# A change to a kernel

A Trainium2 kernel in Tile. Each change is traced through the code before it is run; then its result is given, and at the end why.

## The inputs

From the reference program:

~~~python
kernel_name = 'mk_gnn_resnorm_d2_gnn_r8_7fda78'
def setup_inputs(seed: int=0):
    np.random.seed(seed)
    _w = jnp.asarray
    def _rec_inputs():
        import jax
        import jax.numpy as jnp
        _gk = jax.random.key(seed)
        x = -0.0002117 + 1 * jax.random.normal(jax.random.fold_in(_gk, 1), (12500, 256), jnp.float32)
        src = jax.random.randint(jax.random.fold_in(_gk, 2), (200000,), 0, 12500, jnp.int32)
        dst = jax.random.randint(jax.random.fold_in(_gk, 3), (200000,), 0, 12500, jnp.int32)
        _o = jnp.argsort(dst, stable=True)
        src = src[_o]
        dst = dst[_o]
        return (x, src, dst)
    x, src, dst = _rec_inputs()
    def _L0_gnn_setup():
        import jax, jax.numpy as jnp
        import numpy as np
        N_NODES = 12500
        N_EDGES = 200000
        D = 256
        def _sage_layer(x, src, dst, inv_deg, W_self, W_neigh, b):
            agg = jax.ops.segment_sum(x[src], dst, num_segments=N_NODES)
            mean = agg * inv_deg[:, None]
            return x @ W_self + mean @ W_neigh + b
        key = jax.random.key(seed)
        ks = jax.random.split(key, 16)
        inp = {'features': jax.random.normal(ks[0], (N_NODES, D), dtype=jnp.float32), 'src': jax.random.randint(ks[1], (N_EDGES,), 0, N_NODES, dtype=jnp.int32), 'dst': jax.random.randint(ks[2], (N_EDGES,), 0, N_NODES, dtype=jnp.int32)}
        scale = 1.0 / np.sqrt(D)
        for i in range(3):
            inp[f'W{i}_self'] = jax.random.normal(ks[3 + 4 * i], (D, D), dtype=jnp.float32) * scale
            inp[f'W{i}_neigh'] = jax.random.normal(ks[4 + 4 * i], (D, D), dtype=jnp.float32) * scale
            inp[f'b{i}'] = jnp.zeros((D,), dtype=jnp.float32)
        return inp
    _L0_gnn_all = _L0_gnn_setup()
    _L0_gnn_in = {k: v for k, v in _L0_gnn_all.items() if k in ('W0_self', 'W0_neigh', 'b0', 'W1_self', 'W1_neigh', 'b1', 'W2_self', 'W2_neigh', 'b2')}
    del _L0_gnn_all
    def _L1_gnn_setup():
        import jax, jax.numpy as jnp
        import numpy as np
        N, D_DIM, K, R = (12500, 256, 4, 16)
        E_RAND = 200000
        ETA, LAM, C = (0.5, 0.1, 0.5)
        key = jax.random.key(seed)
        k1, k2, k3, k4 = jax.random.split(key, 4)
        Z = jax.random.normal(k1, (N, D_DIM), jnp.float32)
        U = jax.random.normal(k2, (K, D_DIM, R), jnp.float32) / np.float32(np.sqrt(D_DIM))
        Dmat = jax.random.normal(k3, (D_DIM, D_DIM), jnp.float32) / np.float32(np.sqrt(D_DIM))
        head_w = jnp.ones((K,), jnp.float32) / K
        rnd = jax.random.randint(k4, (2, E_RAND), 0, N)
        loops = jnp.stack([jnp.arange(N), jnp.arange(N)])
        edge_index = jnp.concatenate([rnd, loops], axis=1)
        return {'Z': Z, 'U': U, 'Dmat': Dmat, 'head_w': head_w, 'edge_index': edge_index}
    _L1_gnn_all = _L1_gnn_setup()
    _L1_gnn_in = {k: v for k, v in _L1_gnn_all.items() if k in ('U', 'Dmat', 'head_w')}
    del _L1_gnn_all
    return {'x': x, 'src': src, 'dst': dst, 'L0_gnn_W0_self': _L0_gnn_in['W0_self'], 'L0_gnn_W0_neigh': _L0_gnn_in['W0_neigh'], 'L0_gnn_b0': _L0_gnn_in['b0'], 'L0_gnn_W1_self': _L0_gnn_in['W1_self'], 'L0_gnn_W1_neigh': _L0_gnn_in['W1_neigh'], 'L0_gnn_b1': _L0_gnn_in['b1'], 'L0_gnn_W2_self': _L0_gnn_in['W2_self'], 'L0_gnn_W2_neigh': _L0_gnn_in['W2_neigh'], 'L0_gnn_b2': _L0_gnn_in['b2'], 'L1_gnn_U': _L1_gnn_in['U'], 'L1_gnn_Dmat': _L1_gnn_in['Dmat'], 'L1_gnn_head_w': _L1_gnn_in['head_w']}
~~~

## The kernel

This version passes the check below. Parts that the changes do not touch are left out, as marked.

~~~python
from contextlib import ExitStack
import concourse.bass as bass
import concourse.tile as tile
from concourse import mybir
from concourse.bass import ds
from concourse.masks import make_identity
from concourse._compat import with_exitstack
F32 = mybir.dt.float32
F32R = mybir.dt.float32r
BF16 = mybir.dt.bfloat16
I32 = mybir.dt.int32
U8 = mybir.dt.uint8
AF = mybir.ActivationFunctionType
OP = mybir.AluOpType
AX = mybir.AxisListType
PSUM = bass.MemoryType.PSUM
DRAM = bass.MemoryType.DRAM
SP = mybir.EngineType.SP
P = 128
NB = 125
TE = 125
GT = 14
GE = P * GT
XW = 264
PAD = 20000
# ... lines 26 to 37 stand in the diff
def tile_gnn_resnorm(
    ctx: ExitStack,
    tc: tile.TileContext,
    x: bass.AP,
    src: bass.AP,
    dst: bass.AP,
    w_self,
# ... lines 45 to 50 left out
):
    nc = tc.nc
    N, D = x.shape
    E = src.shape[0]
    K, _, R = u.shape
    KR = K * R
    DC = D // P
    NBLK = N // NB
    NG = -(-E // GE)
    L = len(w_self)
    AW = KR + K
    N0 = N - ND * P
    NQ = -(-N // P)
    NP = NQ * P
# ... lines 65 to 71 stand in the diff
    hs_d = [dram.tile([NP, 2 * D], F32, name=f"hs{l}_d") for l in range(L)]
    cnt_d = dram.tile([P, ND, NQ * P], U8, name="cnt_d")
    ends_d = dram.tile([N + P, 1], F32, name="ends_d")
    z_d = dram.tile([N, 2 * D], F32, name="z_d")
    zu_d = dram.tile([N, KR], F32, name="zu_d")
    rel_d = dram.tile([NG * GT, P], F32, name="rel_d")
# ... lines 78 to 86 stand in the diff
                   allow_small_or_imprecise_dtypes=True)
    npidx = const.tile([P, 1], F32, name="npidx")
    nc.vector.tensor_scalar_mul(npidx, pidx, -1.0)
    ones = const.tile([P, P], F32, name="ones")
    nc.vector.memset(ones, 1.0)
    eps_t = const.tile([P, 1], F32, name="eps_t")
    nc.vector.memset(eps_t, EPS)
    shrink = const.tile([P, 1], F32, name="shrink")
    nc.vector.memset(shrink, -0.05)
    def load_w(pool, ap, name, bufs=1):
# ... lines 97 to 99 left out
    def load_sage(pool, l):
        b = pool.tile([P, D], F32, name="b", bufs=2)
        nc.scalar.dma_start(b, bias[l][None, :].to_broadcast([P, D]))
        return load_w(pool, w_self[l], "ws", 2), load_w(pool, w_neigh[l], "wn", 2), b
    srcI = const.tile([P, NG, GT], I32, name="srcI")
    rel = const.tile([P, NG, GT], F32, name="rel")
    delta = const.tile([P, NG], F32, name="delta")
    starts = const.tile([1, NG], I32, name="starts")
    srel = const.tile([P, NGS, GT], F32, name="srel")
    sdelta = const.tile([P, NGS], F32, name="sdelta")
    sstarts = const.tile([1, NGS], I32, name="sstarts")
    mrel = const.tile([P, NM, GT], F32, name="mrel")
    mstarts = const.tile([1, NM], I32, name="mstarts")
    flag = const.tile([1, 1], I32, name="flag")
    calm = const.tile([1, 1], I32, name="calm")
    gz = const.tile([P, DC, D], F32, name="gz")
    gu = const.tile([KR, D], F32, name="gu")
    hmask = const.tile([KR, K], F32, name="hmask")
    with tc.tile_pool(name="prep", bufs=1) as prep, \
            tc.tile_pool(name="prep_ps", bufs=2, space=PSUM) as pps:
        dstI = prep.tile([P, NG, GT], I32, name="dstI")
        nc.vector.memset(dstI[:, NG - 1], PAD)
        nc.vector.memset(srcI[:, NG - 1], 0)
        last = (NG - 1) * GE
        full, rest = divmod(E - last, GT)
        EC = E // TE
        dall = prep.tile([TE, EC + SL], I32, name="dall")
        nc.vector.memset(dall[:, EC:], PAD)
        for t, ap, q in ((dstI, dst, nc.sync), (srcI, src, nc.scalar)):
            q.dma_start(t[:, :NG - 1], ap[:last].rearrange("(g p j) -> p g j", p=P, j=GT))
            q.dma_start(t[:full, NG - 1], ap[last:last + full * GT].rearrange("(p j) -> p j", j=GT))
            if rest:
                q.dma_start(t[full:full + 1, NG - 1, :rest], ap[E - rest:][None, :])
        nc.sync.dma_start(dall[:, :EC], dst.rearrange("(p j) -> p j", p=TE))
# ... lines 134 to 141 stand in the diff
        nc.vector.reduce_sum(vsum, viol, axis=AX.X)
        brow = prep.tile([1, NG], F32, name="brow")
        nc.vector.tensor_scalar(brow, dstI[0:1, :, 0], float(N - P), 0.0, op0=OP.min, op1=OP.max)
        nc.vector.memset(brow[:, 0:1], 0.0)
        nc.vector.tensor_copy(starts, brow)
        pb = pps.tile([P, NG], F32, name="pb", bufs=1)
        nc.tensor.matmul(pb, ones[0:1, :], brow, start=True, stop=True)
        base = prep.tile([P, NG], F32, name="base")
        nc.vector.tensor_copy(base, pb)
        nc.vector.memset(delta[:, 0:1], 0.0)
        nc.vector.tensor_sub(delta[:, 1:], base[:, 1:], base[:, :NG - 1])
        nc.vector.tensor_tensor(rel, dstI, base.unsqueeze(2).to_broadcast([P, NG, GT]), op=OP.subtract)
        srow = prep.tile([1, NGS], F32, name="srow")
        nc.vector.tensor_scalar_min(srow, brow[:, :NGS], float(N0 - P))
        nc.vector.tensor_copy(sstarts, srow)
        pb2 = pps.tile([P, NGS], F32, name="pb", bufs=1)
        nc.tensor.matmul(pb2, ones[0:1, :], srow, start=True, stop=True)
        sbase = prep.tile([P, NGS], F32, name="sbase")
        nc.vector.tensor_copy(sbase, pb2)
        nc.vector.memset(sdelta[:, 0:1], 0.0)
        nc.vector.tensor_sub(sdelta[:, 1:], sbase[:, 1:], sbase[:, :NGS - 1])
        nc.vector.tensor_tensor(srel, dstI[:, :NGS], sbase.unsqueeze(2).to_broadcast([P, NGS, GT]), op=OP.subtract)
        nc.vector.tensor_copy(mstarts, dstI[0:1, GD:, 0])
        mrow = prep.tile([1, NM], F32, name="mrow")
        nc.vector.tensor_copy(mrow, mstarts)
        pb3 = pps.tile([P, NM], F32, name="pb", bufs=1)
        nc.tensor.matmul(pb3, ones[0:1, :], mrow, start=True, stop=True)
        mbase = prep.tile([P, NM], F32, name="mbase")
# ... lines 170 to 179 stand in the diff
        gap = prep.tile([P, NG], F32, name="gap")
        nc.vector.tensor_scalar(gap, delta, float(P), None, op0=OP.is_gt)
        nc.vector.reduce_sum(bad[:, 1:2], gap, axis=AX.X)
        nc.vector.tensor_scalar(bad[:, 2:3], base[:, NG - 1:], float(N - P), None, op0=OP.is_lt)
        bads = prep.tile([P, 1], F32, name="bads")
# ... lines 185 to 191 stand in the diff
        uall = const.tile([P, DC, K, R], F32, name="uall")
        for c in range(DC):
            nc.scalar.dma_start(uall[:, c], u[:, c * P:(c + 1) * P, :].rearrange("k p r -> p k r"))
        hw = prep.tile([KR, K], F32, name="hw")
        nc.scalar.dma_start(hw, head_w[None, :].to_broadcast([KR, K]))
        gram = prep.tile([P, DC, D], F32, name="gram")
        for c in range(DC):
            pt = pps.tile([P, D], F32, name="pt")
            for j in range(DC):
                nc.tensor.matmul(pt, dm[:, j, c * P:(c + 1) * P], dm[:, j], start=j == 0, stop=j == DC - 1)
            nc.vector.tensor_copy(gram[:, c], pt)
        g1 = prep.tile([P, DC, D], F32, name="g1")
        for c in range(DC):
            pt = pps.tile([P, D], F32, name="pt")
            for k in range(DC):
                nc.tensor.matmul(pt, gram[:, k, c * P:(c + 1) * P], dm[:, k], start=k == 0, stop=k == DC - 1)
            nc.vector.tensor_sub(g1[:, c], dm[:, c], pt)
            nc.vector.tensor_scalar_mul(g1[:, c], g1[:, c], 0.5)
            nc.vector.tensor_add(g1[:, c, c * P:(c + 1) * P], g1[:, c, c * P:(c + 1) * P], ident)
        nc.vector.tensor_scalar_mul(gz, g1, 0.5)
        ptu = pps.tile([P, D], F32, name="pt")
# ... lines 213 to 215 left out
        hv = prep.tile([KR, K], F32, name="hv")
        nc.gpsimd.iota(hv, pattern=[[-R, K]], base=0, channel_multiplier=1,
                       allow_small_or_imprecise_dtypes=True)
        hge = prep.tile([KR, K], F32, name="hge")
        nc.vector.tensor_scalar(hge, hv, 0.0, None, op0=OP.is_ge)
        nc.vector.scalar_tensor_tensor(hmask, hv, float(R), hge, op0=OP.is_lt, op1=OP.mult)
        hmx = prep.tile([KR, 1], F32, name="hmx")
        nc.vector.tensor_reduce(hmx, hw, axis=AX.X, op=OP.max, negate=True)
        hex_ = prep.tile([KR, K], F32, name="hex_")
        nc.scalar.activation(hex_, hw, AF.Exp, bias=hmx)
        hsum = prep.tile([KR, 1], F32, name="hsum")
        nc.vector.reduce_sum(hsum, hex_, axis=AX.X)
        hrec = prep.tile([KR, 1], F32, name="hrec")
        nc.vector.reciprocal(hrec, hsum)
        hsel = prep.tile([KR, K], F32, name="hsel")
        hrow = prep.tile([KR, 1], F32, name="hrow")
        nc.vector.tensor_mul(hsel, hex_, hmask)
        nc.vector.reduce_sum(hrow, hsel, axis=AX.X)
        nc.vector.tensor_mul(hrow, hrow, hrec)
        nc.vector.tensor_scalar(gu, ptu[:KR, :], hrow, 0.5, op0=OP.mult, op1=OP.mult)
    def layernorm(wk, y, o):
        n = y.shape[0]
# ... lines 238 to 243 left out
        nc.vector.reciprocal(rs, rs)
        return nc.vector.tensor_scalar(o, y, mv[:, 0:1], rs, op0=OP.subtract, op1=OP.mult)
    def sage_own(wk, ps, wts, h, alone):
        n = h.shape[0]
        pt = ps.tile([P, 2, DC, n], F32, name="pT")
# ... lines 249 to 252 left out
        po = ps.tile([n, D], F32, name="pO")
# ... lines 254 to 264 left out
    def sage_post(wk, ps, l, wts, h, agg, inv, hn, xb):
        n = h.shape[0]
        pt, hT, po = sage_own(wk, ps, wts, h, False)
        mean = wk.tile([n, D], F32, name="mean")
        nc.scalar.activation(mean, agg, AF.Copy, scale=inv)
# ... lines 270 to 275 left out
    def project(wk, ps, zz, zu):
        n = zz.shape[0]
        pt = ps.tile([P, DC, n], F32, name="pT")
        for c in range(DC):
            nc.tensor.transpose(pt[:, c], zz[:, c * P:(c + 1) * P], ident[:n, :n])
        zT = wk.tile([P, DC, n], F32, name="zT")
        nc.vector.tensor_copy(zT, pt)
        pz = ps.tile([n, KR + D], F32, name="pT")
# ... lines 284 to 288 left out
        nc.scalar.activation(zz[:, D:], pz[:, KR:], AF.Copy)
        return nc.vector.tensor_copy(zu, pz[:, :KR])
    def attention_post(wk, ps, zz, acc, eps=1e-16, op=OP.add):
        n = zz.shape[0]
        den = wk.tile([n, K], F32, name="den")
        nc.vector.tensor_scalar(den, acc[:, KR:AW], eps, None, op0=op)
        nc.vector.reciprocal(den, den)
        ag = wk.tile([n, KR], F32, name="ag")
        nc.vector.tensor_mul(ag.rearrange("p (k r) -> p k r", r=R),
                             acc[:, :KR].rearrange("p (k r) -> p k r", r=R),
                             den.unsqueeze(2).to_broadcast([n, K, R]))
        pa = ps.tile([P, n], F32, name="pT")
        nc.tensor.transpose(pa[:KR], ag, ident[:n, :n])
        agT = wk.tile([KR, n], F32, name="agT")
        nc.scalar.activation(agT, pa[:KR], AF.Copy)
        pg = ps.tile([n, D], F32, name="pO")
# ... lines 305 to 310 left out
    def gather(dst_ap, table, idx):
        return nc.gpsimd.indirect_dma_start(
            out=dst_ap, out_offset=None, in_=table,
            in_offset=bass.IndirectOffsetOnAxis(ap=idx, axis=0))
    DATA = mybir.DependencyReason.DATA
    AFTER = mybir.DependencyInfo(mybir.DependencyClass.NoSync, DATA)
    DONE = mybir.DependencyInfo(mybir.DependencyClass.Sync, DATA)
    loads = [None]
    def group_rows(g, prior, how, first_of=starts):
        ins, (first,) = nc.values_load_multi_w_load_instructions(
            first_of[0:1, g:g + 1], engines=[SP], min_val=0, max_val=N - 1 if first_of is mstarts else N - P,
            skip_runtime_bounds_check_because="starts is held within 0 and N - P where it is made, mstarts has nodes")
        if prior is not None:
            for i in ins:
                tc.add_manual_dep(i.ins, prior.ins.name, how, reason="short-lived registers")
        return ds(first, P)
    def load_rows(t, table, g, first_of=starts):
        loads[0] = nc.sync.dma_start(t, table[group_rows(g, loads[0], AFTER, first_of), :])
    def store_rows(table, t, g, made, first_of=starts):
        nc.sync.dma_start(table[group_rows(g, made, DONE, first_of), :], t)
    def after(first, then):
        tc.add_manual_dep(then.ins, first.ins.name, AFTER, reason="the order of the work")
    steps = const.tile([P, P], F32, name="steps")
    nc.vector.tensor_scalar(steps, iota, -1.0, pidx, op0=OP.mult, op1=OP.add)
    def group_consts(cps, n=P):
        c = cps.tile([P, n], F32, name="gconst")
# ... lines 337 to 343 stand in the diff
    def carry(wk, pa, d, before):
        sh = wk.tile([P, P], F32, name="sh")
        nc.vector.tensor_scalar(sh, steps, d, None, op0=OP.is_equal)
        return nc.tensor.matmul(pa, sh, before, start=False, stop=True)
    def fast_sage():
        with ExitStack() as fx:
            wp = fx.enter_context(tc.tile_pool(name="sage_w", bufs=1))
            wk = fx.enter_context(tc.tile_pool(name="sage", bufs=2))
            cps = fx.enter_context(tc.tile_pool(name="sage_c", bufs=1, space=PSUM))
            ps = fx.enter_context(tc.tile_pool(name="sage_ps", bufs=1, space=PSUM))
            wts = [load_sage(wp, l) for l in range(2)]
            inv = wp.tile([P, NGS], F32, name="inv")
            invd = wp.tile([P, ND], F32, name="invd")
            top = wp.tile([P, K], F32, name="top")
# ... lines 358 to 364 stand in the diff
                m = min(P, NG * GT - a)
                pr = ps.tile([P, P], F32, name="pT")
                nc.tensor.transpose(pr[:m], rows2[:, a:a + m], ident)
                rt = wk.tile([P, P], F32, name="rt")
                nc.scalar.activation(rt[:m], pr[:m], AF.Copy)
                nc.sync.dma_start(rel_d[a:a + m, :], rt[:m])
            hq = [t.rearrange("(b p) c -> p b c", p=P) for t in hs_d]
            def clear(pool):
                zf = pool.tile([NP - N, 2 * D], F32, name="keys")
                nc.vector.memset(zf, 0.0)
                for t in hs_d:
                    nc.scalar.dma_start(t[N:, :], zf)
            def split(pool, psum, xt, hs):
                n, w = xt.shape[0], xt.shape[1]
                nc.scalar.activation(hs[:, 0], xt, AF.Copy)
                ph = psum.tile([n, w], F32, name="pc", bufs=2)
                nc.scalar.activation(ph, hs[:, 0].bitcast(F32), AF.Copy)
                return nc.vector.tensor_tensor(hs[:, 1], xt, ph, op=OP.subtract)
            def split_x(pool, psum, a, m):
                xt = wk.tile([P, D], F32, name="xb")
                nc.sync.dma_start(xt[:m], x[a:a + m, :])
                hs = pool.tile([P, 2, D], F32R, name="hs")
                split(pool, psum, xt[:m], hs[:m])
# ... lines 388 to 399 stand in the diff
                nc.sync.dma_start(invd, ends_d[N0:N, :].rearrange("(d p) o -> p (d o)", p=P))
# ... lines 401 to 481 stand in the diff
                    nc.scalar.activation(hs[:, :D], po, AF.Relu)
                    hf = hs.bitcast(F32)
                    made = nc.vector.scalar_tensor_tensor(hs[:, D:], po, 0.0, hf[:, :D],
                                                          op0=OP.max, op1=OP.subtract)
                    put(hs_d[l + 1], hf, made)
                    return
                zu = wk.tile([P, KR], F32, name="zu")
                made = project(wk, ps, hn, zu)
                put(zu_d, zu, made)
                put(z_d, hn, made)
# ... lines 492 to 494 left out
                nc.vector.reduce_sum(nrm, sq.rearrange("p (k r) -> p k r", r=R), axis=AX.X)
                nc.vector.tensor_max(top, top, nrm)
            def sweeps(l, dk, dps):
                table = x if l == 0 else hd[l - 1]
                sg = SG if l else SG0
                sc = sg * P
                cq = cnt_d.rearrange("p k (b d) -> p k b d", d=P)
                for k0 in range(0, ND, sg):
                    assert len(whole) >= k0 + sg
                    px = [[dps.tile([P, 512], F32, name=f"px{f}{i}") for i in range(sc // 512)] for f in range(DC)]
                    for b in range(NQ):
                        if b % CB == 0:
                            c8 = dk.tile([P, sg, CB, P], U8, name="c8", bufs=3)
                            nc.sync.dma_start(c8, cq[:, k0:k0 + sg, b:b + CB])
                        if b % ZB == 0:
                            hz = dk.tile([P, ZB, 2 * D], F32, name="hz", bufs=3)
                            nc.sync.dma_start(hz, hq[l][:, b:b + ZB])
                        c32 = dk.tile([P, sc], F32R, name="c32", bufs=3)
                        nc.scalar.activation(c32.rearrange("p (k d) -> p k d", d=P), c8[:, :, b % CB], AF.Copy)
                        made = []
                        for f in range(DC):
                            for part in range(2):
                                a = part * D + f * P
                                for i in range(sc // 512):
                                    made.append(nc.tensor.matmul(
# ... lines 520 to 525 stand in the diff
                        for i in range(sc // 512):
                            nc.scalar.activation(aggT[:, f, i * 512:(i + 1) * 512], px[f][i], AF.Copy)
                    for d in range(sg):
                        at = N0 + (k0 + d) * P
                        rows = slice(at, at + P)
                        hb = wk.tile([P, D], F32, name="hb", bufs=3)
                        nc.sync.dma_start(hb, table[rows, :])
                        xb = None
                        if l == L - 1:
                            xb = wk.tile([P, D], F32, name="xb")
                            nc.sync.dma_start(xb, x[rows, :])
                        _, _, po = sage_own(wk, ps, wts[l], hb, True)
                        pn = ps.tile([P, D], F32, name="pO")
                        for c in range(DC):
                            nc.tensor.matmul(pn, aggT[:, c, d * P:(d + 1) * P], wts[l][1][:, c],
                                             start=c == 0, stop=c == DC - 1)
                        own = wk.tile([P, D], F32, name="own")
                        nc.scalar.activation(own, po, AF.Copy)
                        nc.vector.scalar_tensor_tensor(pn, pn, invd[:, k0 + d:k0 + d + 1], own,
                                                       op0=OP.mult, op1=OP.add)
                        hn = wk.tile([P, D if l < L - 1 else 2 * D], F32, name="hn")
                        sage_end(wk, l, wts[l], pn, hn[:, :D], xb)
                        def put(t, tile_, made):
                            nc.sync.dma_start(t[rows, :], tile_)
                        if l < L - 1:
                            put(hd[l], hn, None)
                        finish(l, hn, pn, put)
                        yield []
# ... lines 554 to 567 stand in the diff
                before, last = None, None
                if l and l + 1 < L:
                    wts.append(load_sage(wp, l + 1))
                with ExitStack() as lx:
                    done, formed, counted = 0, 0, 0
                    dk = lx.enter_context(tc.tile_pool(name="dense", bufs=2))
                    dps = lx.enter_context(tc.tile_pool(name="dense_ps", bufs=1, space=PSUM))
                    steps_ = sweeps(l, dk, dps)
# ... lines 576 to 582 stand in the diff
                        load_rows(hb, table, g, sstarts)
                        xb = None
                        if l == L - 1:
                            xb = wk.tile([P, D], F32, name="xb")
                            load_rows(xb, x, g, sstarts)
                        oh = onehot(wk, nodes, srel[:, g])
                        xg = wk.tile([P, GT, XW], F32, name="xg", bufs=3)
                        if l == 0:
                            nc.vector.memset(xg[:, :, D:W], 1.0)
                        for j in range(GT):
                            i = gather(xg[:, j, :D], table, srcI[:, g, j:j + 1])
                            if last is not None:
                                after(last, i)
                            last = i
                        pa = ps.tile([P, D + 1], F32, name="pA")
                        for j in range(GT):
                            end = nc.tensor.matmul(pa[:, :W], oh[:, j], xg[:, j, :W],
                                                   start=j == 0, stop=g == 0 and j == GT - 1)
                        if g:
                            end = carry(wk, pa[:, :W], sdelta[:, g:g + 1], before[:, :W])
                        if l == 0:
                            deg = wk.tile([P, 1], F32, name="deg")
                            nc.vector.tensor_scalar_max(deg, pa[:, D:], 1.0)
                            nc.vector.reciprocal(inv[:, g:g + 1], deg)
                        hn = wk.tile([P, D if l < L - 1 else 2 * D], F32, name="hn")
                        made, po = sage_post(wk, ps, l, wts[l], hb, pa[:, :D], inv[:, g:g + 1], hn[:, :D], xb)
                        before = wk.tile([P, D + 1], F32, name="agg")
                        nc.scalar.activation(before[:, :W], pa[:, :W], AF.Copy)
                        if l < L - 1:
# ... lines 612 to 618 stand in the diff
                                    if counted == NM:
                                        inv_degrees(tk)
                            for _ in range(13):
# ... lines 622 to 639 stand in the diff
            pt = ps.tile([1, P], F32, name="pT")
            nc.tensor.transpose(pt, t1, ident)
            t2 = wp.tile([1, 1], F32, name="t2")
            nc.vector.reduce_max(t2, pt, axis=AX.X)
            nc.vector.tensor_scalar(calm, t2, SMAX, None, op0=OP.is_le)
    def fast_attention():
        loads[0] = None
        H = GT // 2
        with tc.tile_pool(name="att", bufs=2) as wk, \
                tc.tile_pool(name="att_c", bufs=1, space=PSUM) as cps, \
                tc.tile_pool(name="att_ps", bufs=2, space=PSUM) as ps:
            nodes = group_consts(cps)
            before = None
            for g in range(NG):
# ... lines 654 to 657 left out
                ohT = wk.tile([P, GT, P], F32, name="ohT", bufs=3)
                nc.sync.dma_start(ohT.rearrange("p j e -> p (j e)"),
                                  rel_d[g * GT:(g + 1) * GT, :].rearrange("j e -> (j e)")[None, :]
                                  .to_broadcast([P, GT * P]))
                zs = wk.tile([P, GT, KR], F32, name="zs", bufs=4)
                for j in range(GT):
                    gather(zs[:, j], zu_d, srcI[:, g, j:j + 1])
                oh = onehot(wk, nodes, rel[:, g])
                nc.scalar.activation(ohT, ohT, AF.Abs, bias=npidx)
                nc.scalar.activation(ohT, ohT, AF.Relu, scale=-1.0, bias=1.0)
                w = wk.tile([P, GT, AW], F32, name="w")
                for a in (0, H):
# ... lines 670 to 675 left out
                    nc.vector.reduce_sum(lg, wz.rearrange("p t (k r) -> p t k r", r=R), axis=AX.X)
                    nc.scalar.activation(wp, lg, AF.Exp, scale=0.25)
                    pe = ps.tile([P, H, K], F32, name="pE", bufs=1)
                    nc.scalar.activation(pe, wp, AF.Copy)
                    nc.vector.tensor_mul(wz.rearrange("p t (k r) -> p t k r", r=R),
                                         zg.rearrange("p t (k r) -> p t k r", r=R),
                                         pe.unsqueeze(3).to_broadcast([P, H, K, R]))
                pa = ps.tile([P, D], F32, name="pO")
                for j in range(GT):
                    nc.tensor.matmul(pa[:, :AW], oh[:, j], w[:, j],
                                     start=j == 0, stop=g == 0 and j == GT - 1)
# ... lines 687 to 689 left out
                nc.scalar.activation(acc, pa[:, :AW], AF.Copy)
                before = acc
                o, made = attention_post(wk, ps, zb, acc, 1e-30, OP.max)
                store_rows(out, o, g, made)
    NTE = E // TE
    agg_d = dram.tile([N + TE, D + 1], F32, name="agg_d")
    max_d = dram.tile([N + TE, K], F32, name="max_d")
    acc_d = dram.tile([N + TE, AW], F32, name="acc_d")
    tril = const.tile([TE, TE], F32, name="tril")
    nc.vector.tensor_scalar(tril, iota[:TE, :TE], pidx[:TE], None, op0=OP.is_lt)
    def fill(table, width, value):
        with tc.tile_pool(name="fill", bufs=1) as wk:
# ... lines 702 to 711 left out
    def same(wk, ps, di):
        df = wk.tile([TE, 1], F32, name="df")
        nc.vector.tensor_copy(df, di)
        pt = ps.tile([TE, TE], F32, name="pS")
        nc.tensor.transpose(pt, df.to_broadcast([TE, TE]), ident[:TE, :TE])
        s = wk.tile([TE, TE], F32, name="s")
        nc.vector.tensor_scalar(s, pt, df, None, op0=OP.is_equal)
# ... lines 719 to 721 left out
        nc.vector.reduce_max(dup, low, axis=AX.X)
        spare = wk.tile([TE, 1], F32, name="spare")
        nc.vector.scalar_tensor_tensor(spare, pidx[:TE], float(N), df, op0=OP.add, op1=OP.subtract)
        at = wk.tile([TE, 1], I32, name="at")
        nc.vector.scalar_tensor_tensor(at, spare, dup, df, op0=OP.mult, op1=OP.add)
# ... lines 727 to 741 left out
    def general_sage():
        for l in range(L):
            table = x if l == 0 else hd[l - 1]
            fill(agg_d, D + 1, 0.0)
            with tc.tile_pool(name="ge", bufs=1) as wk, tc.tile_pool(name="ge_ps", bufs=1, space=PSUM) as ps:
                with tc.For_i(0, NTE, 1) as i:
# ... lines 748 to 753 left out
                    s, at = same(wk, ps, di)
# ... lines 755 to 759 left out
            with tc.tile_pool(name="gn", bufs=1) as wk, tc.tile_pool(name="gn_ps", bufs=1, space=PSUM) as ps:
                wts = load_sage(wk, l)
                with tc.For_i(0, NBLK, 1) as i:
                    rows = ds(i * NB, NB)
# ... lines 764 to 771 left out
                    iv = wk.tile([NB, 1], F32, name="iv")
# ... lines 773 to 784 left out
    def general_attention():
        fill(max_d, K, -BIG)
        with tc.tile_pool(name="gm", bufs=1) as wk, tc.tile_pool(name="gm_ps", bufs=1, space=PSUM) as ps:
            with tc.For_i(0, NTE, 1) as i:
                si, di = edges(wk, i)
                _, lg = logits(wk, si, di)
                cur = wk.tile([TE, K], F32, name="cur")
                gather(cur, max_d, di[:, :1])
                s, at = same(wk, ps, di)
# ... lines 794 to 805 left out
        with tc.tile_pool(name="gs", bufs=1) as wk, tc.tile_pool(name="gs_ps", bufs=1, space=PSUM) as ps:
            with tc.For_i(0, NTE, 1) as i:
# ... lines 808 to 813 left out
                s, at = same(wk, ps, di)
# ... lines 815 to 825 left out
        with tc.tile_pool(name="go", bufs=1) as wk, tc.tile_pool(name="go_ps", bufs=1, space=PSUM) as ps:
            with tc.For_i(0, NBLK, 1) as i:
                rows = ds(i * NB, NB)
# ... lines 829 to 832 left out
                o, _ = attention_post(wk, ps, zb, ab)
                nc.sync.dma_start(out[rows, :], o)
    ok = nc.values_load(flag[0:1, 0:1], min_val=0, max_val=1)
# ... lines 836 to 869 left out
~~~

## The check

Each version is built for the chip and then run in the instruction-level simulator with its race detector on. The run must end, and the outputs must be finite and agree with the reference within bounds. A version can fail by a data race, a semaphore race, a deadlock, NaN or inf, wrong values, a read of memory that it has not written, or a refusal by the build. The simulator fills memory that was never written with NaN and refuses most reads of bytes that still belong to an earlier tile. Tile gives a tile its slot at its first write; tiles of one tag take their slots in the order in which the code first writes them, while other ready work may be reordered; a deadlock over slots is found when the kernel is built.

## Change 1, to the kernel above

~~~diff
--- before.py
+++ after.py
@@ -26,12 +26,13 @@
 BIG = 1.0e30
 ND = 32
 SG0, SG = 4, 8
-SL = 64
+NC = 4
+SL = 128
 SLACK = 704
 ZB = 2
 CB = 7
-NC = 4
-CP = 8
+CP = 4
+LAG = 7
 SMAX = 240.0
 EPS = 1e-5
 @with_exitstack
@@ -65,7 +66,9 @@
     NGS = -(-(E * N0 // N + SLACK) // GE)
     GD = (E * N0 // N - SLACK) // GE
     NM = NG - GD
-    assert NQ % CB == 0 and NQ % ZB == 0 and NC * NQ <= 512 and NGS < NG and ND % SG == 0 and SG % SG0 == 0
+    NU = ND // SG0
+    part_groups = [min(NM, -(-(E * (N0 + (u + 1) * SG0 * P) // N + SLACK - GD * GE) // GE)) for u in range(NU)]
+    assert NQ % CB == 0 and NQ % ZB == 0 and NC * NQ < 512 and N0 % NC == 0 and SL == P == SG0 * P // NC and NGS < NG and ND % SG == 0 and SG % SG0 == 0
     assert N % NB == 0 and E % TE == 0 and D == 2 * P and KR == 64 and N + P < PAD and L > 1
     dram = ctx.enter_context(tc.tile_pool(name="dram", bufs=1, space=DRAM))
     hd = [dram.tile([N, D], F32, name=f"h{l}_d") for l in range(L - 1)]
@@ -78,9 +81,9 @@
     const = ctx.enter_context(tc.tile_pool(name="const", bufs=1))
     ident = const.tile([P, P], F32, name="ident")
     make_identity(nc, ident)
-    longer = const.tile([P, 2 * P], F32, name="longer")
+    longer = const.tile([P, 512], F32, name="longer")
     iota = longer[:, :P]
-    nc.gpsimd.iota(longer, pattern=[[1, 2 * P]], base=0, channel_multiplier=0,
+    nc.gpsimd.iota(longer, pattern=[[1, 512]], base=0, channel_multiplier=0,
                    allow_small_or_imprecise_dtypes=True)
     pidx = const.tile([P, 1], F32, name="pidx")
     nc.gpsimd.iota(pidx, pattern=[[0, 1]], base=0, channel_multiplier=1,
@@ -134,8 +137,10 @@
         nc.sync.dma_start(dall[:TE - 1, EC:], bass.AP(dst.tensor, EC, [[EC, TE - 1], [1, SL]]))
         viol = prep.tile([TE, EC], F32, name="viol")
         nc.vector.tensor_tensor(viol, dall[:, :EC], dall[:, 1:EC + 1], op=OP.is_gt)
+        four = prep.tile([TE, EC + SL], I32, name="four")
+        nc.vector.tensor_scalar(four, dall, 2, None, op0=OP.logical_shift_right)
         many = prep.tile([TE, EC], F32, name="many")
-        nc.vector.tensor_tensor(many, dall[:, :EC], dall[:, SL:], op=OP.is_equal)
+        nc.vector.tensor_tensor(many, four[:, :EC], four[:, SL:], op=OP.is_equal)
         nc.vector.scalar_tensor_tensor(many, dall[:, :EC], float(N0), many, op0=OP.is_ge, op1=OP.mult)
         nc.vector.tensor_add(viol, viol, many)
         vsum = prep.tile([TE, 1], F32, name="vsum")
@@ -170,10 +175,16 @@
         nc.vector.tensor_copy(mbase, pb3)
         nc.vector.tensor_tensor(mrel, dstI[:, GD:], mbase.unsqueeze(2).to_broadcast([P, NM, GT]), op=OP.subtract)
         bad = prep.tile([P, 3], F32, name="bad")
-        outs = prep.tile([1, 2], F32, name="outs")
-        nc.vector.tensor_scalar(outs[:, 0:1], dstI[0:1, NGS:NGS + 1, 0], float(N0), None, op0=OP.is_lt)
-        nc.vector.tensor_scalar(outs[:, 1:2], mrow[:, 0:1], float(N0), None, op0=OP.is_ge)
-        nc.vector.tensor_add(outs[:, 0:1], outs[:, 0:1], outs[:, 1:2])
+        least = prep.tile([1, NM + 2], F32, name="least")
+        nc.vector.memset(least, 0.0)
+        for i, m in enumerate(part_groups):
+            if m < NM:
+                nc.vector.memset(least[:, m:m + 1], float(N0 + (i + 1) * SG0 * P))
+        nc.vector.tensor_tensor(least[:, :NM], mrow, least[:, :NM], op=OP.is_lt)
+        nc.vector.tensor_scalar(least[:, NM:NM + 1], dstI[0:1, NGS:NGS + 1, 0], float(N0), None, op0=OP.is_lt)
+        nc.vector.tensor_scalar(least[:, NM + 1:], mrow[:, 0:1], float(N0), None, op0=OP.is_ge)
+        outs = prep.tile([1, 1], F32, name="outs")
+        nc.vector.reduce_sum(outs, least, axis=AX.X)
         far = prep.tile([P, NG * GT], F32, name="far")
         nc.vector.tensor_scalar(far, rel.rearrange("p g j -> p (g j)"), float(P), None, op0=OP.is_ge)
         nc.vector.reduce_sum(bad[:, 0:1], far, axis=AX.X)
@@ -185,7 +196,7 @@
         nc.vector.reduce_sum(bads, bad, axis=AX.X)
         pv = pps.tile([1, 1], F32, name="pv", bufs=1)
         nc.tensor.matmul(pv, vsum, ones[:TE, 0:1], start=True, stop=False)
-        nc.tensor.matmul(pv, outs[:, 0:1], ones[0:1, 0:1], start=False, stop=False)
+        nc.tensor.matmul(pv, outs, ones[0:1, 0:1], start=False, stop=False)
         nc.tensor.matmul(pv, bads, ones[:, 0:1], start=False, stop=True)
         nc.vector.tensor_scalar(flag, pv, float(NG * GE - E), None, op0=OP.is_equal)
         dm = load_w(prep, dmat, "dm")
@@ -337,7 +348,7 @@
         nc.vector.tensor_copy(c, longer[:, :n])
         return c
     def onehot(wk, nodes, r, dt=F32, name="oh", op=OP.is_equal):
-        oh = wk.tile([P, GT, P], dt, name=name, bufs=2 if dt == F32 else 1)
+        oh = wk.tile([P, GT, P], dt, name=name)
         nc.vector.tensor_tensor(oh, r.unsqueeze(2).to_broadcast([P, GT, P]),
                                 nodes.unsqueeze(1).to_broadcast([P, GT, P]), op=op)
         return oh
@@ -358,7 +369,7 @@
             nc.vector.memset(top, 0.0)
             ones16 = wp.tile([P, 1], BF16, name="ones16")
             nc.vector.memset(ones16, 1.0)
-            span = group_consts(cps, 2 * P)
+            span = group_consts(cps, 512)
             nodes = span[:, :P]
             rows2 = rel.rearrange("p g j -> p (g j)")
             for a in range(0, NG * GT, P):
@@ -388,12 +399,13 @@
                 nc.sync.dma_start(hs_d[0][a:a + m, :], hs[:m].rearrange("p a d -> p (a d)").bitcast(F32))
             def row_ends(g):
                 oh = onehot(wk, nodes, mrel[:, g], BF16, "oh16", OP.is_le)
-                pn = ps.tile([P, D], F32, name="pO")
+                pn = ps.tile([1, P], F32, name="pO")
                 for j in range(GT):
-                    nc.tensor.matmul(pn[:, 0:1], oh[:, j], ones16, start=j == 0, stop=j == GT - 1)
-                num = wk.tile([P, 1], F32, name="num")
-                made = nc.vector.tensor_scalar(num, pn[:, 0:1], float((GD + g) * GE), None, op0=OP.add)
-                store_rows(ends_d, num, g, made, mstarts)
+                    nc.tensor.matmul(pn, ones16, oh[:, j], start=j == 0, stop=j == GT - 1)
+                num = wk.tile([1, P], F32, name="num")
+                made = nc.vector.tensor_scalar(num, pn, float((GD + g) * GE), None, op0=OP.add)
+                rows = group_rows(g, made, DONE, mstarts)
+                nc.sync.dma_start(ends_d[rows, :].rearrange("n o -> o n"), num)
             def inv_degrees(pool):
                 lo = pool.tile([P, ND], F32, name="lo_")
                 nc.sync.dma_start(lo, ends_d[N0 - 1:N - 1, :].rearrange("(d p) o -> p (d o)", p=P))
@@ -401,81 +413,67 @@
                 nc.vector.tensor_sub(invd, invd, lo)
                 nc.vector.tensor_scalar_max(invd, invd, 1.0)
                 nc.vector.reciprocal(invd, invd)
-            TS = SG0 * P // (2 * P)
-            sources = src[:, None]
-            def load_edges(pool, s):
-                at = N0 + s * SG0 * P
-                lim = pool.tile([P, 2, TS, 2], F32, name="lim")
+            sources, ends = src[:, None], dst[:, None]
+            held, whole, chain = [], [], [None]
+            def chained(first, last):
+                if chain[0] is not None:
+                    after(chain[0], first)
+                chain[0] = last
+            def load_edges(pool, u):
+                at = N0 + u * SG0 * P
+                lim = pool.tile([P, 1], F32, name="lim")
+                nc.sync.dma_start(lim, ends_d[at - 1:at - 1 + SG0 * P, :].rearrange("(i t) o -> i (t o)", t=NC)[:, 0:1])
+                nc.vector.tensor_scalar_min(lim, lim, float(E - SL))
+                org = pool.tile([P, 1], I32, name="org")
+                nc.vector.tensor_copy(org, lim)
+                el = pool.tile([P, 2, SL], I32, name="el")
+                gather(el[:, 0], sources, org)
+                gather(el[:, 1], ends, org)
+                yield
+                lead = pool.tile([P, 1], F32, name="lead")
+                nc.vector.tensor_scalar(lead, pidx, float(NC), float(at), op0=OP.mult, op1=OP.add)
+                part = pool.tile([P, 2, SL], I32, name="part")
+                nc.vector.tensor_scalar(part[:, 0], el[:, 0], P - 1, None, op0=OP.bitwise_and)
+                nc.vector.tensor_scalar(part[:, 1], el[:, 0], 7, None, op0=OP.logical_shift_right)
+                keys = pool.tile([P, 4, SL], F32, name="keys")
+                nc.vector.tensor_copy(keys[:, :2], part)
+                node, ok = keys[:, 2], keys[:, 3]
+                nc.vector.tensor_scalar(node, el[:, 1], lead, None, op0=OP.subtract)
+                nc.vector.tensor_scalar(ok, node, 0.0, None, op0=OP.is_ge)
+                nc.vector.scalar_tensor_tensor(ok, node, float(NC), ok, op0=OP.is_lt, op1=OP.mult)
+                nc.vector.scalar_tensor_tensor(node, keys[:, 1], float(NC), node, op0=OP.mult, op1=OP.add)
+                nc.vector.scalar_tensor_tensor(keys[:, 1], node, 1.0, ok, op0=OP.add, op1=OP.mult)
+                kt = pool.tile([P, 2, P], F32, name="kt", bufs=2)
+                pt = ps.tile([P, 2, P], F32, name="pT")
                 for i in range(2):
-                    nc.sync.dma_start(lim[:, i], ends_d[at - 1 + i:at - 1 + i + SG0 * P, :]
-                                      .rearrange("(m i t) o -> i m (t o)", i=P, t=2))
-                org = pool.tile([P, TS, 2], F32, name="org")
-                nc.vector.tensor_scalar_min(org, lim[:, 0], float(E - SL))
-                orgI = pool.tile([P, TS, 2], I32, name="orgI")
-                nc.vector.tensor_copy(orgI, org)
-                for i in range(2):
-                    nc.vector.tensor_sub(lim[:, i], lim[:, i], org)
-                el = pool.tile([P, TS, 2, SL], I32, name="el")
-                for m in range(TS):
-                    for q in range(2):
-                        gather(el[:, m, q], sources, orgI[:, m, q:q + 1])
-                yield
-                shape = [P, 2 * TS, SL]
-                place = iota[:, :SL].unsqueeze(1).to_broadcast(shape)
-                elm = el.rearrange("p m q j -> p (m q) j")
-                ok = pool.tile(shape, F32, name="ok")
-                ok2 = pool.tile(shape, F32, name="part")
-                for t, i, op in ((ok, 0, OP.is_ge), (ok2, 1, OP.is_lt)):
-                    nc.vector.tensor_tensor(t, place, lim[:, i].rearrange("p m q -> p (m q)").unsqueeze(2)
-                                            .to_broadcast(shape), op=op)
-                nc.vector.tensor_mul(ok, ok, ok2)
-                part = pool.tile(shape, I32, name="part")
-                keys = pool.tile([P, 2, 2 * TS, SL], F32, name="keys")
-                nc.vector.tensor_scalar(part, elm, P - 1, None, op0=OP.bitwise_and)
-                nc.vector.tensor_copy(keys[:, 0], part)
-                part = pool.tile(shape, I32, name="part")
-                nc.vector.tensor_scalar(part, elm, 7, None, op0=OP.logical_shift_right)
-                nc.vector.tensor_copy(keys[:, 1], part)
-                kv, okv = [t.rearrange("p (m q) j -> p m q j", q=2) for t in (keys[:, 1], ok)]
-                for q in range(2):
-                    nc.vector.scalar_tensor_tensor(kv[:, :, q], kv[:, :, q], 1.0 + q * NQ, okv[:, :, q],
-                                                   op0=OP.add, op1=OP.mult)
-                kt = pool.tile([P, TS, 2, P], F32, name="kt", bufs=2)
-                for m in range(TS):
-                    pt = ps.tile([P, 2, P], F32, name="pT")
-                    for i in range(2):
-                        nc.tensor.transpose(pt[:, i], keys[:, i, 2 * m:2 * m + 2].rearrange("p q j -> p (q j)"), ident)
-                    nc.scalar.activation(kt[:, m], pt, AF.Copy)
+                    nc.tensor.transpose(pt[:, i], keys[:, i], ident)
+                nc.scalar.activation(kt, pt, AF.Copy)
                 held.append(kt)
-            def build(pool, psum, s):
-                for _ in load_edges(pool, s):
+            def build(pool, psum, u):
+                for _ in load_edges(pool, u):
                     yield
                 kt = held.pop(0)
-                for m in range(TS):
-                    for i0 in range(0, P, CP):
-                        ka = [kt[:, m, i, i0:i0 + CP].unsqueeze(2) for i in range(2)]
-                        oa = pool.tile([P, CP, P], BF16, name="oa", bufs=2)
-                        nc.vector.tensor_tensor(oa, ka[0].to_broadcast([P, CP, P]),
-                                                span[:, :P].unsqueeze(1).to_broadcast([P, CP, P]), op=OP.is_equal)
-                        ob = pool.tile([P, CP, 2 * NQ], BF16, name="ob", bufs=2)
-                        nc.vector.tensor_tensor(ob, ka[1].to_broadcast([P, CP, 2 * NQ]),
-                                                span[:, 1:2 * NQ + 1].unsqueeze(1).to_broadcast([P, CP, 2 * NQ]),
+                for i0 in range(0, P, CP):
+                    oa = pool.tile([P, CP, P], BF16, name="oa", bufs=2)
+                    ob = pool.tile([P, CP, NQ * NC], BF16, name="ob", bufs=2)
+                    for i, t, first in ((0, oa, 0), (1, ob, 1)):
+                        nc.vector.tensor_tensor(t, kt[:, i, i0:i0 + CP].unsqueeze(2).to_broadcast(t.shape),
+                                                span[:, first:first + t.shape[2]].unsqueeze(1).to_broadcast(t.shape),
                                                 op=OP.is_equal)
-                        if i0 % (P // 2) == 0:
+                    for i in range(CP):
+                        d = (i0 + i) * NC % P
+                        if d == 0:
                             win = pool.tile([P, NQ, P], U8, name="win", bufs=2)
-                        for i in range(0, CP, NC // 2):
-                            pc = psum.tile([P, NC, NQ], F32, name="pc", bufs=2)
-                            for n in range(NC // 2):
-                                nc.tensor.matmul(pc[:, 2 * n:2 * n + 2].rearrange("p n b -> p (n b)"),
-                                                 oa[:, i + n], ob[:, i + n], start=True, stop=True)
-                            d = 2 * (i0 % (P // 2) + i)
-                            nc.scalar.activation(win[:, :, d:d + NC].rearrange("p b d -> p d b"), pc, AF.Copy)
-                            yield
-                        if (i0 + CP) % (P // 2) == 0:
-                            k = s * SG0 + 2 * m + i0 // (P // 2)
+                        pc = psum.tile([P, NQ, NC], F32, name="pc", bufs=2)
+                        mm = nc.tensor.matmul(pc.rearrange("p b d -> p (b d)"), oa[:, i], ob[:, i],
+                                              start=True, stop=True)
+                        chained(mm, mm)
+                        nc.scalar.activation(win[:, :, d:d + NC], pc, AF.Copy)
+                        yield
+                        if d + NC == P:
+                            k = u * SG0 + (i0 + i) * NC // P
                             nc.scalar.dma_start(cnt_d[:, k], win.rearrange("p b d -> p (b d)"))
                             whole.append(k)
-            held, whole = [], []
             def finish(l, hn, po, put):
                 if l < L - 1:
                     hs = wk.tile([P, 2 * D], F32R, name="hs")
@@ -520,6 +518,7 @@
                                         px[f][i], hz[:, b % ZB, a:a + P].bitcast(F32R),
                                         c32[:, i * 512:(i + 1) * 512],
                                         start=b == 0 and part == 0, stop=b == NQ - 1 and part == 1))
+                        chained(made[0], made[-1])
                         yield made
                     aggT = dk.tile([P, DC, sc], F32, name="aggT", bufs=1)
                     for f in range(DC):
@@ -554,14 +553,16 @@
             STEPS = ND // SG * (NQ + SG)
             STEPS0 = ND // SG0 * (NQ + SG0)
             PER = SG0 * P // NC + 1
-            BUILDS = ND // SG0 * PER + 1
-            G1, GB = 9, 54
+            BUILDS = NU * PER + 1
+            G1, GB = 7, 54
             def due(l, g):
                 if l:
-                    return STEPS * (g + 1) // (NGS - 1)
-                return max(0, STEPS0 * (g + 1 - G1) // (NGS - 1 - G1))
+                    return min(STEPS, STEPS * (g + 1) // (NGS - LAG))
+                return min(STEPS0, max(0, STEPS0 * (g + 1 - G1) // (NGS - LAG - G1)))
             def built(g):
-                return max(0, BUILDS * (g - 1) // (GB - 2)) if g < GB - 1 else BUILDS
+                if g < G1:
+                    return (PER + 1) * (g + 1) // G1
+                return min(BUILDS, PER + 1 + (BUILDS - PER - 1) * (g + 1 - G1) // (GB - G1))
             for l in range(L):
                 table = x if l == 0 else hd[l - 1]
                 W = D + 1 if l == 0 else D
@@ -576,7 +577,7 @@
                     if l == 0:
                         tk = lx.enter_context(tc.tile_pool(name="tabs", bufs=1))
                         clear(tk)
-                        forming = (0 for s in range(ND // SG0) for _ in build(tk, dps, s))
+                        forming = (0 for u in range(NU) for _ in build(tk, dps, u))
                         xrows = list(range(0, N, P))
                     for g in range(NGS):
                         hb = wk.tile([P, D], F32, name="hb", bufs=3)
@@ -612,7 +613,7 @@
                             store_rows(hd[l], hn, g, made, sstarts)
                         finish(l, hn, po, lambda t, tile_, made: store_rows(t, tile_, g, made, sstarts))
                         if l == 0:
-                            for _ in range(12 if g == 0 else 2):
+                            for _ in range(8 if g == 0 else 2):
                                 if counted < NM:
                                     row_ends(counted)
                                     counted += 1
@@ -622,18 +623,19 @@
                                 if xrows:
                                     a = xrows.pop(0)
                                     split_x(tk, dps, a, min(P, N - a))
-                        first = True
                         todo, more = due(l, g) - done, built(g) - formed if l == 0 else 0
-                        for i in range(max(todo, more)):
-                            for _ in range((i + 1) * more // max(todo, more) - i * more // max(todo, more)):
+                        if l == 0:
+                            assert counted >= part_groups[min(NU - 1, (formed + more) // PER)]
+                        n = max(todo, more)
+                        for i in range(n):
+                            for _ in range((i + 1) * more // n - i * more // n):
                                 next(forming, None)
                                 formed += 1
-                            if (i + 1) * todo // max(todo, more) > i * todo // max(todo, more):
+                            if (i + 1) * todo // n > i * todo // n:
                                 made = next(steps_, None)
                                 done += 1
-                                if made and first:
+                                if made and i == 0:
                                     after(end, made[0])
-                                    first = False
                     assert next(steps_, None) is None and (l or next(forming, None) is None)
             t1 = wp.tile([P, 1], F32, name="t1")
             nc.vector.reduce_max(t1, top, axis=AX.X)
~~~

### Trace

1. Diff in order.
   - Constants: SL 128, NC 4, CP 4, LAG 7.
   - `part_groups`, `NU` and a new assert.
   - `longer` is 512 wide.
   - `four` feeds `many`.
   - `least` and a smaller `outs` feed the flag.
   - `oh16` gets two slots, and `span` becomes 512 wide in PSUM.
   - `row_ends` yields a `[1, P]` row.
   - `load_edges` and `build` now work on quads of four nodes (tags lim, org, el, lead, part, keys, kt, oa, ob, win, pc).
   - `chained` orders matmuls.
   - `due`, `built` and the g loop get new counts.

2. Constants. N=12500 gives N0=8404, NQ=98, NG=112, NGS=76, GD=74, NM=38, NU=8. The assert needs 4*98=392<512, 8404%4=0 and 128==128==512//4, and all hold. `part_groups`: u=0 is (142656+704-132608)/1792 = 6 exactly; then 11, 16, 20, 25, 29, 34; u=7 is 68096/1792 = 38 exactly.

3. Flag. Does `least` mark good data as bad? Column 6 holds 8916, so dst[143360] must be at least 8916. Edges below node 8916 average 142656 with a spread near 200, so the margin of 704 is about 3.5 spreads. Other columns have at least that count margin, and u=7 is skipped by `if m < NM`. Unset columns are 0, and `mrow < 0` is false. Columns 38 and 39 are written before `reduce_sum`. A rare miss would select the general path rather than a wrong result. `four` compares quads 128 edges apart; a quad averages 64 edges with a spread of 8, so none should exceed 128. N0 is a multiple of 4, so the aligned quads match those used later.

4. `row_ends`. lhsT is `ones16` [128,1] and rhs is `oh[:, j]` [128,128], so the output is [1,128], matching `pn`. Fourteen matmuls accumulate with `start=j == 0`, alone in the pO bank. The fp32 sums are exact. The store `ends_d[rows, :].rearrange("n o -> o n")` is [1,128] on both sides. `made` still precedes the register load through DONE, and overlapping rows are still written through the same tracked DRAM tile.

5. Are all rows read by `lim` written and final? u=0 reads rows 8403, 8407, …, 8911. `mrow[0] >= N0` is flagged, so group 0 starts at 8403 or below. Gaps above 128 are flagged, and group 6 starts at 8916 or above, so groups 0 to 5 cover through row 8915 and group 6 changes none of these. Six groups must be emitted first. At g=0 `counted` is 8, and the build begins only afterwards in that trip. This closes on `assert counted >= part_groups[...]`, evaluated next.

6. Counts. A build yields once in `load_edges` and 128 times in its loop, so PER=129 and BUILDS=1033. built(0)=18 needs 6 groups and has 8. built(6)=130 gives index 1, needs 11 and has 20. built(7)=149 again needs 11. By g=15 the total is 302, which needs 16 and has 38. At g=53 it is 130+903=1033, with 38 groups available. The final `next(forming, None) is None` holds after 1032 yields.

7. Does a sweep outrun `whole`? Call 130 appends k=3. The first sweep step falls at g=7 (due 816*1//62=13), with built(6)=130 already formed. k0=4 begins at step 103, in trip g=14; built(13)=130+134=264, above the 259 needed. k0=8 begins at step 205, in trip g=22; built(21)=418 exceeds 388. Builds run 19 a trip against 13 steps, so the lead grows. The source rows `hs_d[0]` need 98 splits; 13 a trip completes them in g=7, before the sweep code of that trip. `due` reaches 816 at g=68, and 424 for later layers; the final next returns None. n=0 merely gives an empty loop.

8. `load_edges`. `lim` is the end before each quad, hence its first edge, clamped to E-128, so each gather of 128 elements stays inside E. `node` is dst - (4p+at), and `ok` is 0<=node<4. `keys[:, 1]` becomes ((src>>7)*4+node+1)*ok, at most 392, and zero for strangers. keys slots 2 and 3 are written before they are read. Two [128,128] transposes fill `pt`, and `kt` copies it.

9. `build`. `oa` matches src&127 against span 0..127, and `ob` matches against span[1:393], so column b*4+n receives the edge. `pc` viewed "b d" has the same order, at 1568 bytes in one bank. `win[:, :, d:d + NC]` takes d=0,4,…,124; every byte is written before the store, and k=u*4+q//32. The last quad, q=127, has d=124 and k=u*4+3. These layouts agree with `cq`. Each Vector compare takes one tensor from PSUM (`span`) and one from SBUF; the Trainium skill's PSUM page allows one PSUM tensor input.

10. PSUM space: cps 1 bank, ps 3 (pT, pO, pA), layer 0 dps px0, px1 and two pc, for 8. Later layers have four px and no pc, again 8. `span` of 512 fp32 is exactly one bank, which its padded tile already occupied.

11. SBUF in layer 0: `oh16` +3584, `longer` +1024, `num` about +960; kt -2048, oa -2048, `ok` -1024. The net is near +0.5 KiB. Later layers lack the tabs pool. The total cannot be formed from the printed lines, but the growth is small.

12. Deadlock from `chained`? Each edge runs from an earlier emitted PE instruction to a later one, and `pc`, `kt`, `win`, `c32` are consumed before their next reuse in code order. A sweep's count load depends on a win store emitted earlier. So no new edge points backwards. `chain[0]` crosses layers inside the one function, as `loads` does. Dropping `after(end, made[0])` when builds outnumber steps removes only a NoSync hint; data dependencies stay tracked by Tile.

13. Is `t.shape`, or a whole tile `org` as a gather index, acceptable? `gather(cur, ...)` and `h.shape` use tiles like access patterns elsewhere; `org` is [P,1] I32, as the earlier index slices were.

14. Weighing. No fault was followed to a failure. The riskiest new access is the early `lim` read of `ends_d` while later groups are still to be written; the `least` test together with `assert counted >= part_groups[...]` closes it. Remaining doubt lies in the unformed SBUF total and the new schedule edges. The forecast is that the version will pass.

Verdict before the run: it passes the check (chance of passing: 83 in 100).

### Result

The version read memory that it had not written, or went out of bounds.

~~~text
RuntimeError: Attempt to read data for sbuf tensor invd_289 (id: 67) accessed memory that's potentially conflicting with
  - dall_110 (line 129, id: 28)
~~~

## Trying a fix

The message says that a read of `invd` met bytes still belonging to `dall`, a tile of the closed `prep` pool: `invd` was read before it was written. `inv_degrees(tk)` writes it once `counted` equals `NM`, 38. With `range(8 if g == 0 else 2)` the count is 8+2*14=36 after g=14, so the write comes in trip 15. But `G1 = 7` and `LAG = 7` give due(0,14)=816*8//62=105, and a sweep's step 99, after 98 steps over `b`, uses `invd[:, k0 + d:k0 + d + 1]`. The cut from 12 to 8, with the earlier sweep, set this off; step 7 compared the sweep with `whole` and the splits only. Trip 14 must reach 38 first, so 10 at g=0 supplies 10+28. That leaves the new sweep schedule untouched.

~~~diff
--- before.py
+++ after.py
@@ -614,5 +614,5 @@
                         finish(l, hn, po, lambda t, tile_, made: store_rows(t, tile_, g, made, sstarts))
                         if l == 0:
-                            for _ in range(8 if g == 0 else 2):
+                            for _ in range(10 if g == 0 else 2):
                                 if counted < NM:
                                     row_ends(counted)
~~~

At g=13 the sweep stands at 92 steps, short of 99. At g=14 `counted` reaches 38 and `inv_degrees` is emitted before that trip's sweep code, so Tile orders the read behind the write. The `part_groups` assert only gains groups, and no tile grows. The first run stopped at this read, so wrong counts or a race in the new quad code may still be hidden behind it; the layouts recounted in steps 8 and 9 hold. Chance of passing: 88 in 100.

The patched version passed the check.

The run confirms that filling `invd` by g=14 ends the refused read; it was not run on a chip. The patch cures the fault: 10+2*14=38 puts `inv_degrees(tk)` ahead of that trip's sweep code. It gives up two of the four groups that the change took out of trip 0. No trip is left to spare: a sweep one trip earlier would reopen the fault, and an assert in layer 0 that `counted` has reached `NM`, placed just before `for d in range(sg):`, would catch that. Beside the assert on `whole` it would stand too early: the first sweep step falls at g=7, when `counted` is 24.

## Why change 1 failed

The check refuses most reads of bytes still held by an earlier tile, and Tile orders a read only behind writes emitted before it. Before the change, `12 + 2g` reached `NM` at g=13, while the first tail came at g=17 (`due` 98 at g=16, 111 at g=17). A chip (not run) would be harmed: by emission order the first four tails multiply by leftover bytes.

The trace in hindsight. Step 7 went wrong by omission. It computed "k0=4 begins at step 103, in trip g=14", so the four tails before it are in that trip too. Step 6 has 38 groups at g=15, and at two a trip that leaves 36 at g=14. Setting the two side by side shows the read one trip early.

Step 5 asked whether `ends_d` rows were ready for `lim`, and no step asked it for `invd`. The assert it relied on covers only the build's rows.

Step 12's "data dependencies stay tracked by Tile" does not help: a write emitted after the read is only ordered behind it.

Step 14 named the wrong access as riskiest. The patched version keeps the recounted `part_groups`, `built` and `due` values and passes.

To carry over. When a change retimes interleaved generators, compare for each shared tile the place that emits the last write a read needs with the place that emits that read, by trip and by order within the trip, not only the producers guarded by asserts.
